# Attention + FFN kernel: weight rounding and exactness checks moved into the first attention pass, and the interleaving order of attention, layer-norm and FFN steps revised

A Trainium2 kernel in raw Bass, reviewed for correctness before it was run.

## The reference

~~~python
import numpy as np
import jax
import jax.numpy as jnp
def _softmax(x, axis=-1):
    return jax.nn.softmax(x, axis=axis)
def _gelu(x):
    return jax.nn.gelu(x, approximate=True)
def _silu(x):
    return jax.nn.silu(x)
def _sigmoid(x):
    return jax.nn.sigmoid(x)
def _layernorm(x, axis=-1, eps=1e-05):
    m = jnp.mean(x, axis=axis, keepdims=True)
    v = jnp.var(x, axis=axis, keepdims=True)
    return (x - m) / jnp.sqrt(v + eps)
def _scatter_add(tgt, idx, src, axis=0):
    return tgt.at[idx].add(src)
def _segment_sum(src, seg, n):
    return jax.ops.segment_sum(src, seg, n)
kernel_name = 'mk_xattn_ffn_d1_seqx_r4_3297f5'
def setup_inputs(seed: int=0):
    np.random.seed(seed)
    _w = jnp.asarray
    def _rec_inputs():
        import jax
        import jax.numpy as jnp
        _rk = jax.random.key(seed)
        x = 7.22e-05 + 1 * jax.random.normal(jax.random.fold_in(_rk, 1), (32, 256, 256), jnp.float32)
        _lenS = 256 - jax.random.randint(jax.random.fold_in(_rk, 7), (32,), 0, max(1, 256 // 4) + 1, jnp.int32)
        _lenS2 = 77 - jax.random.randint(jax.random.fold_in(_rk, 8), (32,), 0, max(1, 77 // 4) + 1, jnp.int32)
        _ctx_1024P = jax.random.normal(jax.random.fold_in(_rk, 11), (32, 16, 256), jnp.float32)
        _ctx_1024c = jax.random.dirichlet(jax.random.fold_in(_rk, 511), 0.3 * jnp.ones((16,), jnp.float32), (32, 77))
        _ctx_1024t = jnp.einsum('bsk,bkd->bsd', _ctx_1024c, _ctx_1024P)
        _ctx_1024t = _ctx_1024t * jax.lax.rsqrt(jnp.mean(jnp.square(_ctx_1024t)) + 1e-12) * 0.953939
        ctx_1024 = 4.13588e-05 + 0.999923 * (_ctx_1024t + 0.3 * jax.random.normal(jax.random.fold_in(_rk, 611), (32, 77, 256), jnp.float32))
        return (x, ctx_1024)
    x, ctx_1024 = _rec_inputs()
    def _L0_xattn_setup():
        import jax, jax.numpy as jnp
        import numpy as np
        B, T, D, H = (4, 512, 256, 8)
        HD = D // H
        def _heads(t):
            b, t_, _ = t.shape
            return t.reshape(b, t_, H, HD).transpose(0, 2, 1, 3)
        key = jax.random.key(seed)
        ks = jax.random.split(key, 10)
        s = 1.0 / np.sqrt(D)
        return {'x': jax.random.normal(ks[0], (B, T, D), jnp.float32), 'y': jax.random.normal(ks[1], (B, T, D), jnp.float32), 'Wq': jax.random.normal(ks[2], (D, D), jnp.float32) * s, 'bq': jnp.zeros((D,), jnp.float32), 'Wk': jax.random.normal(ks[3], (D, D), jnp.float32) * s, 'bk': jnp.zeros((D,), jnp.float32), 'Wv': jax.random.normal(ks[4], (D, D), jnp.float32) * s, 'bv': jnp.zeros((D,), jnp.float32), 'Wo': jax.random.normal(ks[5], (D, D), jnp.float32) * s, 'bo': jnp.zeros((D,), jnp.float32)}
    _L0_xattn_all = _L0_xattn_setup()
    _L0_xattn_in = {k: v for k, v in _L0_xattn_all.items() if k in ('Wq', 'bq', 'Wk', 'bk', 'Wv', 'bv', 'Wo', 'bo')}
    del _L0_xattn_all
    def _L0_ffn_setup():
        import jax, jax.numpy as jnp
        import numpy as np
        D_IN, D_HID = (256, 1024)
        def _ternary(key, shape):
            return jax.random.randint(key, shape, -1, 2).astype(jnp.float32)
        def _tlin(x, w, s):
            return jnp.einsum('bsi,oi->bso', x, w) * s
        key = jax.random.key(seed)
        ks = jax.random.split(key, 12)
        inv = lambda fan: 1.0 / np.sqrt(fan).astype(np.float32)
        return {'x': jax.random.normal(ks[0], (4, 512, D_IN), dtype=jnp.float32), 'w1_w': _ternary(ks[1], (D_HID, D_IN)), 'w1_s': jax.random.uniform(ks[2], (D_HID,), dtype=jnp.float32) * inv(D_IN), 'w2_w': _ternary(ks[3], (D_HID, D_IN)), 'w2_s': jax.random.uniform(ks[4], (D_HID,), dtype=jnp.float32) * inv(D_IN), 'h1_w': _ternary(ks[5], (D_HID, D_HID)), 'h1_s': jax.random.uniform(ks[6], (D_HID,), dtype=jnp.float32) * inv(D_HID), 'h2_w': _ternary(ks[7], (D_HID, D_HID)), 'h2_s': jax.random.uniform(ks[8], (D_HID,), dtype=jnp.float32) * inv(D_HID), 'w3_w': _ternary(ks[9], (D_IN, D_HID)), 'w3_s': jax.random.uniform(ks[10], (D_IN,), dtype=jnp.float32) * inv(D_HID)}
    _L0_ffn_all = _L0_ffn_setup()
    _L0_ffn_in = {k: v for k, v in _L0_ffn_all.items() if k in ('w1_w', 'w1_s', 'w2_w', 'w2_s', 'h1_w', 'h1_s', 'h2_w', 'h2_s', 'w3_w', 'w3_s')}
    del _L0_ffn_all
    return {'x': x, 'ctx_1024': ctx_1024, 'L0_xattn_Wq': _L0_xattn_in['Wq'], 'L0_xattn_bq': _L0_xattn_in['bq'], 'L0_xattn_Wk': _L0_xattn_in['Wk'], 'L0_xattn_bk': _L0_xattn_in['bk'], 'L0_xattn_Wv': _L0_xattn_in['Wv'], 'L0_xattn_bv': _L0_xattn_in['bv'], 'L0_xattn_Wo': _L0_xattn_in['Wo'], 'L0_xattn_bo': _L0_xattn_in['bo'], 'L0_ffn_w1_w': _L0_ffn_in['w1_w'], 'L0_ffn_w1_s': _L0_ffn_in['w1_s'], 'L0_ffn_w2_w': _L0_ffn_in['w2_w'], 'L0_ffn_w2_s': _L0_ffn_in['w2_s'], 'L0_ffn_h1_w': _L0_ffn_in['h1_w'], 'L0_ffn_h1_s': _L0_ffn_in['h1_s'], 'L0_ffn_h2_w': _L0_ffn_in['h2_w'], 'L0_ffn_h2_s': _L0_ffn_in['h2_s'], 'L0_ffn_w3_w': _L0_ffn_in['w3_w'], 'L0_ffn_w3_s': _L0_ffn_in['w3_s']}
def reference(x, ctx_1024, L0_xattn_Wq, L0_xattn_bq, L0_xattn_Wk, L0_xattn_bk, L0_xattn_Wv, L0_xattn_bv, L0_xattn_Wo, L0_xattn_bo, L0_ffn_w1_w, L0_ffn_w1_s, L0_ffn_w2_w, L0_ffn_w2_s, L0_ffn_h1_w, L0_ffn_h1_s, L0_ffn_h2_w, L0_ffn_h2_s, L0_ffn_w3_w, L0_ffn_w3_s):
    import jax
    import jax.numpy as jnp
    def _L0_xattn_ref(x, y, Wq, bq, Wk, bk, Wv, bv, Wo, bo):
        import jax, jax.numpy as jnp
        import numpy as np
        B, T, D, H = (4, 512, 256, 8)
        HD = D // H
        def _heads(t):
            b, t_, _ = t.shape
            return t.reshape(b, t_, H, HD).transpose(0, 2, 1, 3)
        Tq, Tk = (x.shape[1], y.shape[1])
        q = _heads(x @ Wq.T + bq)
        k = _heads(y @ Wk.T + bk)
        v = _heads(y @ Wv.T + bv)
        scale = 1.0 / np.sqrt(HD)
        logits = jnp.einsum('bhqd,bhkd->bhqk', q, k) * scale
        causal = jnp.triu(jnp.full((Tq, Tk), -jnp.inf, jnp.float32), k=1)
        logits = logits + causal
        attn = jax.nn.softmax(logits, axis=-1)
        ctx = jnp.einsum('bhqk,bhkd->bhqd', attn, v)
        ctx = ctx.transpose(0, 2, 1, 3).reshape(x.shape[0], Tq, D)
        out = ctx @ Wo.T + bo
        return out
    def _L0_ffn_ref(x, w1_w, w1_s, w2_w, w2_s, h1_w, h1_s, h2_w, h2_s, w3_w, w3_s):
        import jax, jax.numpy as jnp
        import numpy as np
        D_IN, D_HID = (256, 1024)
        def _ternary(key, shape):
            return jax.random.randint(key, shape, -1, 2).astype(jnp.float32)
        def _tlin(x, w, s):
            return jnp.einsum('bsi,oi->bso', x, w) * s
        h = jax.nn.silu(_tlin(x, w1_w, w1_s)) * _tlin(x, w2_w, w2_s)
        h = jax.nn.gelu(_tlin(h, h1_w, h1_s), approximate=False)
        h = jax.nn.gelu(_tlin(h, h2_w, h2_s), approximate=False)
        return _tlin(h, w3_w, w3_s)
    x = x + _L0_xattn_ref(_layernorm(x, axis=-1), ctx_1024, L0_xattn_Wq, L0_xattn_bq, L0_xattn_Wk, L0_xattn_bk, L0_xattn_Wv, L0_xattn_bv, L0_xattn_Wo, L0_xattn_bo)
    x = x + _L0_ffn_ref(_layernorm(x, axis=-1), L0_ffn_w1_w, L0_ffn_w1_s, L0_ffn_w2_w, L0_ffn_w2_s, L0_ffn_h1_w, L0_ffn_h1_s, L0_ffn_h2_w, L0_ffn_h2_s, L0_ffn_w3_w, L0_ffn_w3_s)
    return x
_drawn_inputs = setup_inputs
def setup_inputs(seed=0):
    import zlib
    import numpy as np
    out = dict(_drawn_inputs(seed))
    spreads = {'L0_xattn_bq': (0.0, 0.1),
     'L0_xattn_bk': (0.0, 0.1),
     'L0_xattn_bv': (0.0, 0.1),
     'L0_xattn_bo': (0.0, 0.1)}
    factors = {}
    for name, (base, spread) in spreads.items():
        noise = np.random.default_rng([zlib.crc32(name.encode()), seed]).standard_normal(out[name].shape)
        drawn = base * np.exp(spread * noise) if base else spread * noise
        out[name] = jnp.asarray(drawn.astype(out[name].dtype))
    for name, factor in factors.items():
        out[name] = (out[name] * factor).astype(out[name].dtype)
    return out
~~~

## The kernel before

This version passed the check below.

~~~python
from contextlib import ExitStack
import concourse.bass as bass
from concourse import mybir
F32 = mybir.dt.float32
F32R = mybir.dt.float32r
BF16 = mybir.dt.bfloat16
I32 = mybir.dt.int32
ALU = mybir.AluOpType
ACT = mybir.ActivationFunctionType
AX_X = mybir.AxisListType.X
P = 128
B, TQ, TK, D = 32, 256, 77, 256
H = 8
HD = D // H
HID = 1024
TILE = 512
NB = TILE // TQ
NT = B // NB
NQ = TILE // P
KD = D // P
KH = HID // P
HG = H // 4
G4 = 4 * TK
SCALE = float(HD) ** -0.5
EPS = 1e-5
MASKED = -3.0e38
CHUNK = 2048
STAGES = 6
ORDER = [
    ("L1", 0), ("T1", 0), ("L1", 1), ("KV", 0), ("L1", 2), ("Q", 0), ("L1", 3), ("S", 0),
    ("L1", 4), ("S", 1), ("L1", 5), ("S", 2), ("L1", 6), ("S", 3), ("L1", 7),
    ("EXP", 0), ("EXP", 1), ("EXP", 2), ("EXP", 3),
    ("L2", 0), ("L2", 1), ("L2", 2), ("PT", 0), ("L2", 3), ("PT", 1), ("PV", 0), ("L2", 4),
    ("PT", 2), ("L2", 5), ("PT", 3), ("L2", 6), ("PV", 1), ("SEED", 0), ("L2", 7),
    ("L3", 0), ("L3", 1), ("O", 0), ("L3", 2), ("LN2S", 0), ("L3", 3), ("LN2A", 0), ("L3", 4),
    ("T2", 0), ("L3", 5), ("LN1S", 0), ("L3", 6), ("LN1A", 0), ("L3", 7), ("CTX", 0),
    ("L4", 0), ("L4", 1),
]
FFN = ("L1", "L2", "L3", "L4")
NEXT = ("LN1S", "LN1A", "CTX")
def steps(ffn, att, nxt):
    return [(s, n) for s, n in ORDER if (ffn if s in FFN else nxt if s in NEXT else att)]
def build_kernel(nc, x, ctx_t, w_att, vectors, w1, w2, h1, h2, w3, out):
    x_tiles = x.rearrange("(t j p) d -> t p j d", j=NQ, p=P)
    out_tiles = out.rearrange("(t j p) d -> t p j d", j=NQ, p=P)
    ctx_tiles = ctx_t.rearrange("t p k c -> t p (k c)")
    with ExitStack() as es:
        def sem(name):
            return es.enter_context(nc.semaphore(name))
        slab_bytes = 211936
        es.enter_context(nc.sbuf_tensor("slab", [P, slab_bytes // 4], F32))
        base = nc.sbuf_base - slab_bytes
        top = [base]
        def put(name, shape, dt=F32, at=None):
            n = 4 if dt != BF16 else 2
            for s in shape[1:]:
                n *= s
            if at is None:
                at = top[0]
                top[0] += (n + 31) // 32 * 32
                assert top[0] <= base + slab_bytes, (name, top[0] - base)
            return nc.alloc_sbuf_tensor_at(name, shape, dt, offset=at), at
        w1_sb, _ = put("w1_sb", [P, KD, HID], F32R)
        w2_sb, _ = put("w2_sb", [P, KD, HID], F32R)
        h1_sb, _ = put("h1_sb", [P, KH, HID], F32R)
        h2_sb, _ = put("h2_sb", [P, KH, HID], F32R)
        w3_sb, _ = put("w3_sb", [P, KH, D], F32R)
        a_hi, a_hi_at = put("a_hi", [P, KH, TILE], F32R)
        a_lo, a_lo_at = put("a_lo", [P, KH, TILE], F32R)
        b_hi, b_hi_at = put("b_hi", [P, KH, TILE], F32R)
        b_lo, b_lo_at = put("b_lo", [P, KH, TILE], F32R)
        a_f32, _ = put("a_f32", [P, KH, TILE], at=a_lo_at)
        b_f32, _ = put("b_f32", [P, KH, TILE], at=b_lo_at)
        ln1_t, _ = put("ln1_t", [P, KD, TILE], at=b_lo_at)
        q_t, _ = put("q_t", [P, HG, TILE], at=b_lo_at + 4096)
        ctx_sb, _ = put("ctx_sb", [P, KD, NB * TK], at=b_lo_at + 8192)
        stage = [put(f"stage{i}", [P, CHUNK], at=[a_hi_at, a_lo_at, b_hi_at][i // 2] + 8192 * (i % 2))[0]
                 for i in range(STAGES)]
        ln2_hi, ln2_at = put("ln2_hi", [P, KD, TILE], F32R)
        ln2_lo, _ = put("ln2_lo", [P, KD, TILE], F32R)
        attn_t, _ = put("attn_t", [TK, H, TQ], at=ln2_at)
        w_att_sb, _ = put("w_att_sb", [P, 4, KD, D])
        wq_sb, wk_sb, wv_sb, wo_sb = (w_att_sb[:, i] for i in range(4))
        x_in, _ = put("x_in", [P, NQ, D])
        xln, _ = put("xln", [P, NQ, D])
        x1_keep, _ = put("x1_keep", [P, NQ, D])
        out_sb, _ = put("out_sb", [P, NQ, D])
        k_diag, _ = put("k_diag", [P, HG, NB, G4])
        v_sb, _ = put("v_sb", [TK, NB, D])
        probs, probs_at = put("probs", [P, NQ, H * TK])
        heads_t, _ = put("heads_t", [P, KD, TILE], at=probs_at)
        x1, _ = put("x1", [P, NQ, D], at=probs_at + 2 * H * TK * 4)
        ring = [put(f"ring{i}", [P, P])[0] for i in range(2)]
        id32, _ = put("id32", [P, P])
        id16, _ = put("id16", [P, P], BF16)
        mask16, _ = put("mask16", [P, TK], BF16)
        n_small = 4 * KH + 2 * KD
        vec, _ = put("vec", [P, n_small + 3 * D])
        s1_sb, s2_sb, h1s_sb, h2s_sb = (vec[:, KH * i:KH * (i + 1)] for i in range(4))
        bq_sb, bk_sb = (vec[:, 4 * KH + KD * i:4 * KH + KD * (i + 1)] for i in range(2))
        bo_sb, bv_sb, s3_sb = (vec[:, n_small + D * i:n_small + D * (i + 1)] for i in range(3))
        mx, _ = put("mx", [P, NQ, H])
        total, _ = put("total", [P, NQ, H])
        rtotal, _ = put("rtotal", [P, NQ, H])
        st = [put(f"st{i}", [P, NQ, 6])[0] for i in range(2)]
        mv = [put(f"mv{i}", [P, NQ, 2])[0] for i in range(2)]
        veps = [put(f"veps{i}", [P, NQ])[0] for i in range(2)]
        rstd = [put(f"rstd{i}", [P, NQ])[0] for i in range(2)]
        spare, _ = put("spare", [P, 1])
        eps, _ = put("eps", [P, NQ])
        minus_half, _ = put("minus_half", [P, NQ])
        inexact, _ = put("inexact", [P, 11])
        inexact_row, _ = put("inexact_row", [P, 1])
        ones, _ = put("ones", [P, 1])
        flag, _ = put("flag", [1, 1], I32)
        fb = es.enter_context(nc.psum_tensor("ffn_banks", [P, 4, 512], F32))
        ab = es.enter_context(nc.psum_tensor("att_banks", [P, 4, 512], F32))
        x_loaded, ctx_loaded, stored = sem("x_loaded"), sem("ctx_loaded"), sem("stored")
        att_w_loaded, vec_loaded = sem("att_w_loaded"), sem("vec_loaded")
        staged = [sem(f"staged{i}") for i in range(STAGES)]
        ring_loaded = [sem("ring_loaded0"), sem("ring_loaded1")]
        ring_used = sem("ring_used")
        const_set, consts_ready, kdiag_zero = sem("const_set"), sem("consts_ready"), sem("kdiag_zero")
        dve_consts = sem("dve_consts")
        rounded, checked, row_summed = sem("rounded"), sem("checked"), sem("row_summed")
        flag_summed, flag_ready = sem("flag_summed"), sem("flag_ready")
        ln_stats = [sem("ln1_stats"), sem("ln2_stats")]
        ln_mv = [sem("ln1_mv"), sem("ln2_mv")]
        ln_veps = [sem("ln1_veps"), sem("ln2_veps")]
        ln_rstd = [sem("ln1_rstd"), sem("ln2_rstd")]
        ln_ready = [sem("ln1_ready"), sem("ln2_ready")]
        t1_ready, ln1t_done, k_ready, v_ready = sem("t1_ready"), sem("ln1t_done"), sem("k_ready"), sem("v_ready")
        k_done, v_done, q_ready, q_done = sem("k_done"), sem("v_done"), sem("q_ready"), sem("q_done")
        s_ready, max_done, shifted, exp_done = sem("s_ready"), sem("max_done"), sem("shifted"), sem("exp_done")
        sum_done, rsum_done, probs_ready = sem("sum_done"), sem("rsum_done"), sem("probs_ready")
        pt_ready, pt_act_done, pt_dve_done = sem("pt_ready"), sem("pt_act_done"), sem("pt_dve_done")
        pv_ready, heads_done, o_ready = sem("pv_ready"), sem("heads_done"), sem("o_ready")
        x1_seeded, x1_done, x1_kept = sem("x1_seeded"), sem("x1_done"), sem("x1_kept")
        t2_ready, ln2hi_done, ln2t_done = sem("t2_ready"), sem("ln2hi_done"), sem("ln2t_done")
        gate_ready, up_ready, silu_done, up_used = sem("gate_ready"), sem("up_ready"), sem("silu_done"), sem("up_used")
        h1_hi_done, h1_done = sem("h1_hi_done"), sem("h1_done")
        l2_ready, gelu2_done, h2_done = sem("l2_ready"), sem("gelu2_done"), sem("h2_done")
        l3_ready, gelu3_done, h3_done = sem("l3_ready"), sem("gelu3_done"), sem("h3_done")
        l4_ready, out_scaled, out_ready = sem("l4_ready"), sem("out_scaled"), sem("out_ready")
        pieces = []
        for dram, kept, cols in ((w1, w1_sb, HID), (w2, w2_sb, HID), (h1, h1_sb, HID), (h2, h2_sb, HID), (w3, w3_sb, D)):
            k_piece = CHUNK // cols
            for k in range(0, dram.shape[1], k_piece):
                pieces.append((dram[:, k:k + k_piece].rearrange("p k n -> p (k n)"),
                               kept[:, k:k + k_piece].rearrange("p k n -> p (k n)")))
        NP = len(pieces)
        def general_chunks(step, n):
            if step == "L1":
                return [w[:, k, n * P:(n + 1) * P] for w in (w1, w2) for k in range(KD)]
            if step in ("L2", "L3"):
                w = h1 if step == "L2" else h2
                return [w[:, k, n * P:(n + 1) * P] for k in range(KH)]
            return [w3[:, k, c * P:(c + 1) * P] for _ in range(2) for c in range(KD) for k in range(KH)]
        CHUNKS = sum(len(general_chunks(s, n)) for s, n in ORDER if s in FFN)
        chunk_base = {}
        at = 0
        for s, n in ORDER:
            if s in FFN:
                chunk_base[s, n] = at
                at += len(general_chunks(s, n))
        block = es.enter_context(nc.Block())
        def whole_program(eng, one_pass):
            with eng.Fori(0, NT - 2) as f:
                one_pass(f, f + 1, True)
            one_pass(NT - 2, NT - 1, False)
            one_pass(NT - 1, None, False)
        @block.sync
        def _(sp):
            def load_x(t):
                src = x_tiles[t] if isinstance(t, int) else x_tiles[bass.ds(t, 1)].rearrange("a p j d -> (a p) j d")
                sp.dma_start(x_in[:], src).then_inc(x_loaded, 16)
            def load_ctx(t):
                src = ctx_tiles[t] if isinstance(t, int) else ctx_tiles[bass.ds(t, 1)].rearrange("a p c -> (a p) c")
                sp.dma_start(ctx_sb[:].rearrange("p k c -> p (k c)"), src).then_inc(ctx_loaded, 16)
            def load_piece(c):
                if c >= STAGES:
                    sp.wait_ge(checked, c - STAGES + 1)
                sp.dma_start(stage[c % STAGES][:], pieces[c][0]).then_inc(staged[c % STAGES], 16)
            def one_pass(f, a, nxt, general):
                for step, n in steps(f is not None, a is not None, nxt):
                    if step in FFN and general:
                        for i, src in enumerate(general_chunks(step, n)):
                            c = chunk_base[step, n] + i
                            sp.wait_ge(ring_used, CHUNKS * f + c + 1)
                            sp.dma_start(ring[c % 2][:], src).then_inc(ring_loaded[c % 2], 16)
                    if step == "SEED" and nxt:
                        sp.wait_ge(x1_seeded, a + 1)
                        load_x(a + 1)
                    if step == "CTX":
                        if f is None:
                            sp.wait_ge(v_ready, a + 1)
                        else:
                            sp.wait_ge(l3_ready, KH * f + KH)
                        load_ctx(a + 1)
                    if step == "L4" and n == 1:
                        sp.wait_ge(out_ready, 2 * f + 4)
                        dst = out_tiles[f] if isinstance(f, int) else out_tiles[bass.ds(f, 1)].rearrange("a p j d -> (a p) j d")
                        sp.dma_start(dst, out_sb[:]).then_inc(stored, 16)
            load_x(0)
            sp.dma_start(vec[:], vectors).then_inc(vec_loaded, 16)
            load_ctx(0)
            sp.dma_start(w_att_sb[:], w_att).then_inc(att_w_loaded, 16)
            for c in range(STAGES):
                load_piece(c)
            one_pass(None, 0, True, False)
            for c in range(STAGES, NP):
                load_piece(c)
            sp.wait_ge(flag_ready, 1)
            count = sp.value_load(flag[0:1, 0:1], min_val=0, max_val=1 << 23)
            with sp.If(count > 0):
                whole_program(sp, lambda f, a, nxt: one_pass(f, a, nxt, True))
            with sp.Else():
                whole_program(sp, lambda f, a, nxt: one_pass(f, a, nxt, False))
            sp.wait_ge(stored, 16 * (NT + 1))
        @block.tensor
        def _(pe):
            def product(psum, w_sb, rows, hi, lo, ready, base_n, w_is_moving=False):
                for k in range(rows):
                    if ready is not None:
                        pe.wait_ge(ready, base_n + k + 1)
                    for part, x_ap in enumerate((hi(k), lo(k))):
                        left, right = (x_ap, w_sb(k)) if w_is_moving else (w_sb(k), x_ap)
                        mm = nc.tensor.matmul(psum, left, right, start=(k == 0 and part == 0),
                                              stop=(k == rows - 1 and part == 1))
                return mm
            def product_general(psum, c, f, rows, hi, lo, ready, base_n, w_is_moving=False):
                for k in range(rows):
                    if ready is not None:
                        pe.wait_ge(ready, base_n + k + 1)
                    pe.wait_ge(ring_loaded[(c + k) % 2], (16 * (CHUNKS // 2)) * f + 16 * ((c + k) // 2 + 1))
                    for part, x_ap in enumerate((hi(k).bitcast(F32), lo(k).bitcast(F32))):
                        w_ap = ring[(c + k) % 2][:]
                        left, right = (x_ap, w_ap) if w_is_moving else (w_ap, x_ap)
                        mm = nc.tensor.matmul(psum, left, right, start=(k == 0 and part == 0),
                                              stop=(k == rows - 1 and part == 1))
                    mm.then_inc(ring_used, 1)
                return mm
            def signal(sem_, general):
                if general:
                    nc.tensor.drain().then_inc(sem_, 1)
            def one_pass(f, a, nxt, general):
                for step, n in steps(f is not None, a is not None, nxt):
                    c0 = chunk_base.get((step, n))
                    if step == "L1":
                        if n == 0:
                            pe.wait_ge(ln2t_done, f + 1)
                        if n == 1:
                            pe.wait_ge(out_scaled, 2 * f + 2)
                        for i, (w_sb, used, ready) in enumerate(((w1_sb, silu_done, gate_ready), (w2_sb, up_used, up_ready))):
                            if n >= 2:
                                pe.wait_ge(used, KH * f + n - 1)
                            bank = fb[:, 2 * (n % 2) + i, :]
                            hi, lo = (lambda k: ln2_hi[:, k, :]), (lambda k: ln2_lo[:, k, :])
                            if general:
                                product_general(bank, c0 + KD * i, f, KD, hi, lo, None, 0)
                                signal(ready, general)
                            else:
                                product(bank, lambda k: w_sb[:, k, n * P:(n + 1) * P], KD, hi, lo, None, 0).then_inc(ready, 1)
                    if step in ("L2", "L3"):
                        w_sb, src_hi, src_lo, h_done, ready, own = (
                            (h1_sb, a_hi, a_lo, h1_done, l2_ready, gelu2_done) if step == "L2"
                            else (h2_sb, b_hi, b_lo, h2_done, l3_ready, gelu3_done))
                        if n == 0 and step == "L2":
                            pe.wait_ge(silu_done, KH * f + KH - 1)
                        if n == 0 and step == "L3":
                            pe.wait_ge(gelu2_done, KH * f + KH - 3)
                        if n >= 4:
                            pe.wait_ge(own, KH * f + n - 3)
                        hi, lo = (lambda k: src_hi[:, k, :]), (lambda k: src_lo[:, k, :])
                        wait_h = h_done if n == 0 else None
                        bank = fb[:, n % 4, :]
                        if general:
                            product_general(bank, c0, f, KH, hi, lo, wait_h, KH * f)
                            signal(ready, general)
                        else:
                            product(bank, lambda k: w_sb[:, k, n * P:(n + 1) * P], KH, hi, lo, wait_h, KH * f).then_inc(ready, 1)
                    if step == "L4":
                        if n == 0:
                            pe.wait_ge(gelu3_done, KH * f + KH - 1)
                        for i in range(2):
                            j = 2 * n + i
                            hi, lo = (lambda k: a_hi[:, k, j * P:(j + 1) * P]), (lambda k: a_lo[:, k, j * P:(j + 1) * P])
                            wait_h = h3_done if j == 0 else None
                            if general:
                                for h in range(KD):
                                    product_general(fb[:, 2 + n, i * D + h * P:i * D + (h + 1) * P], c0 + (KD * i + h) * KH,
                                                    f, KH, hi, lo, wait_h if h == 0 else None, KH * f, w_is_moving=True)
                            else:
                                mm = product(fb[:, 2 + n, i * D:(i + 1) * D], lambda k: w3_sb[:, k, :], KH, hi, lo,
                                             wait_h, KH * f, w_is_moving=True)
                        if general:
                            signal(l4_ready, general)
                        else:
                            mm.then_inc(l4_ready, 1)
                    if step == "T1":
                        pe.wait_ge(ln_ready[0], a + 1)
                        for k in range(KD):
                            for j in range(NQ):
                                mm = nc.tensor.transpose(ab[:, k, j * P:(j + 1) * P], xln[:, j, k * P:(k + 1) * P], id32[:])
                        mm.then_inc(t1_ready, 1)
                    if step == "KV":
                        pe.wait_ge(ctx_loaded, 16 * (a + 1))
                        for m in range(HG):
                            for k in range(KD):
                                mm = nc.tensor.matmul(ab[:, 2, m * NB * TK:(m + 1) * NB * TK], wk_sb[:, k, m * P:(m + 1) * P],
                                                      ctx_sb[:, k, :], start=(k == 0), stop=(k == KD - 1))
                        mm.then_inc(k_ready, 1)
                        for b in range(NB):
                            for k in range(KD):
                                mm = nc.tensor.matmul(ab[0:TK, 3, b * D:(b + 1) * D], ctx_sb[:, k, b * TK:(b + 1) * TK],
                                                      wv_sb[:, k, :], start=(k == 0), stop=(k == KD - 1))
                        mm.then_inc(v_ready, 1)
                    if step == "Q":
                        pe.wait_ge(ln1t_done, a + 1)
                        for m in range(HG):
                            for k in range(KD):
                                mm = nc.tensor.matmul(ab[:, m, :], wq_sb[:, k, m * P:(m + 1) * P], ln1_t[:, k, :],
                                                      start=(k == 0), stop=(k == KD - 1))
                        mm.then_inc(q_ready, 1)
                    if step == "S":
                        if n == 0:
                            pe.wait_ge(q_done, a + 1)
                            pe.wait_ge(k_done, a + 1)
                            pe.wait_ge(v_done, a + 1)
                        if n >= 2:
                            pe.wait_ge(shifted, NQ * a + n - 1)
                        pair = 2 if n % 2 == 0 else 0
                        first_block = n % (TQ // P) == 0
                        for g in range(HG):
                            mm = nc.tensor.matmul(ab[:, pair + g, 0:G4], q_t[:, g, n * P:(n + 1) * P],
                                                  k_diag[:, g, n // (TQ // P), :], start=True, stop=not first_block)
                            if first_block:
                                mm = nc.tensor.matmul(ab[:, pair + g, 0:G4].rearrange("p (h c) -> p h c", h=4), id16[:],
                                                      mask16[:].unsqueeze(1).broadcast_to([P, 4, TK]), start=False, stop=True)
                        mm.then_inc(s_ready, 1)
                    if step == "PT":
                        pe.wait_ge(probs_ready, NQ * a + n + 1)
                        if n == 3:
                            pe.wait_ge(heads_done, NB * a + 1)
                        pair = (2, 0, 0, 2)[n]
                        for h in range(H):
                            mm = nc.tensor.transpose(ab[0:TK, pair + h // 4, (h % 4) * P:(h % 4 + 1) * P],
                                                     probs[:, n, h * TK:(h + 1) * TK], id32[:])
                        mm.then_inc(pt_ready, 1)
                    if step == "PV":
                        pe.wait_ge(pt_act_done, NQ * a + 2 * n + 2)
                        pe.wait_ge(pt_dve_done, NQ * a + 2 * n + 2)
                        bank = (2, 0)[n]
                        for g in range(HG):
                            for h in range(4):
                                mm = nc.tensor.matmul(ab[HD * h:HD * (h + 1), bank, g * TQ:(g + 1) * TQ],
                                                      v_sb[:, n, (4 * g + h) * HD:(4 * g + h + 1) * HD],
                                                      attn_t[:, 4 * g + h, :], start=True, stop=True)
                        mm.then_inc(pv_ready, 1)
                    if step == "O":
                        pe.wait_ge(heads_done, NB * a + NB)
                        for j in range(NQ):
                            for k in range(KD):
                                mm = nc.tensor.matmul(ab[:, 2 + j // 2, (j % 2) * D:(j % 2 + 1) * D],
                                                      heads_t[:, k, j * P:(j + 1) * P], wo_sb[:, k, :],
                                                      start=(k == 0), stop=(k == KD - 1))
                        mm.then_inc(o_ready, 1)
                    if step == "T2":
                        pe.wait_ge(ln_ready[1], a + 1)
                        for k in range(KD):
                            for j in range(NQ):
                                mm = nc.tensor.transpose(ab[:, k, j * P:(j + 1) * P], xln[:, j, k * P:(k + 1) * P], id32[:])
                        mm.then_inc(t2_ready, 1)
            pe.wait_ge(consts_ready, 1)
            pe.wait_ge(att_w_loaded, 16)
            pe.wait_ge(kdiag_zero, 1)
            one_pass(None, 0, True, False)
            pe.wait_ge(row_summed, 1)
            nc.tensor.matmul(fb[0:1, 0, 0:1], inexact_row[:], ones[:], start=True, stop=True).then_inc(flag_summed, 1)
            pe.wait_ge(flag_ready, 1)
            count = pe.value_load(flag[0:1, 0:1], min_val=0, max_val=1 << 23)
            with pe.If(count > 0):
                whole_program(pe, lambda f, a, nxt: one_pass(f, a, nxt, True))
            with pe.Else():
                whole_program(pe, lambda f, a, nxt: one_pass(f, a, nxt, False))
        @block.scalar
        def _(act):
            def one_pass(f, a, nxt):
                for step, n in steps(f is not None, a is not None, nxt):
                    if step == "L1" and n == 0:
                        act.wait_ge(x1_done, f + 1)
                        act.wait_ge(out_ready, 2 * f + 2)
                        nc.scalar.copy(x1_keep[:], x1[:]).then_inc(x1_kept, 1)
                    if step == "L1":
                        act.wait_ge(gate_ready, KH * f + n + 1)
                        nc.scalar.activation(a_f32[:, n, :], fb[:, 2 * (n % 2), :], ACT.Silu,
                                             scale=s1_sb[:, n:n + 1]).then_inc(silu_done, 1)
                    if step in ("L2", "L3"):
                        f32, hi, scale, ready, done = ((b_f32, b_hi, h1s_sb, l2_ready, gelu2_done) if step == "L2"
                                                       else (a_f32, a_hi, h2s_sb, l3_ready, gelu3_done))
                        act.wait_ge(ready, KH * f + n + 1)
                        nc.scalar.activation(f32[:, n, :], fb[:, n % 4, :], ACT.Gelu, scale=scale[:, n:n + 1])
                        nc.scalar.activation(hi[:, n, :], fb[:, n % 4, :], ACT.Gelu, scale=scale[:, n:n + 1]).then_inc(done, 1)
                    if step == "KV":
                        act.wait_ge(k_ready, a + 1)
                        for g in range(HG):
                            for h in range(4):
                                rows = slice(HD * h, HD * (h + 1))
                                op = nc.scalar.activation(
                                    k_diag[rows, g, :, h * TK:(h + 1) * TK],
                                    ab[rows, 2, g * NB * TK:(g + 1) * NB * TK].rearrange("p (b c) -> p b c", b=NB),
                                    ACT.Identity, bias=bk_sb[rows, g:g + 1])
                        op.then_inc(k_done, 1)
                    if step == "Q":
                        act.wait_ge(q_ready, a + 1)
                        for g in range(HG):
                            op = nc.scalar.activation(q_t[:, g, :], ab[:, g, :], ACT.Identity, bias=bq_sb[:, g:g + 1])
                        op.then_inc(q_done, 1)
                    if step == "EXP":
                        act.wait_ge(shifted, NQ * a + n + 1)
                        nc.scalar.activation(probs[:, n, :], probs[:, n, :], ACT.Exp, scale=SCALE).then_inc(exp_done, 1)
                    if step == "PT":
                        act.wait_ge(pt_ready, NQ * a + n + 1)
                        q0 = (n % 2) * P
                        nc.scalar.copy(attn_t[:, 0:4, q0:q0 + P],
                                       ab[0:TK, (2, 0, 0, 2)[n], :].rearrange("p (h q) -> p h q", h=4)).then_inc(pt_act_done, 1)
                    if step == "PV":
                        act.wait_ge(pv_ready, NB * a + n + 1)
                        nc.scalar.copy(heads_t[:, :, n * TQ:(n + 1) * TQ],
                                       ab[:, (2, 0)[n], :].rearrange("p (g q) -> p g q", g=HG)).then_inc(heads_done, 1)
                    if step == "T2":
                        act.wait_ge(t2_ready, a + 1)
                        nc.scalar.copy(ln2_hi[:], ab[:, 0:2, :]).then_inc(ln2hi_done, 1)
            act.wait_ge(vec_loaded, 16)
            act.wait_ge(kdiag_zero, 1)
            one_pass(None, 0, True)
            for c in range(NP):
                act.wait_ge(staged[c % STAGES], 16 * (c // STAGES + 1))
                nc.scalar.copy(pieces[c][1], stage[c % STAGES][:]).then_inc(rounded, 1)
            whole_program(act, one_pass)
        @block.vector
        def _(dve):
            def ln_stats_of(src, i, a):
                for j in range(NQ):
                    op = nc.vector.bn_stats(st[i][:, j, :], src[:, j, :])
                op.then_inc(ln_stats[i], 1)
                dve.wait_ge(ln_stats[i], a + 1)
                nc.vector.memset(spare[:], 0.0)
                for j in range(NQ):
                    op = nc.vector.bn_aggr(mv[i][:, j, :], st[i][:, j, :])
                op.then_inc(ln_mv[i], 1)
            def ln_apply(src, i, a):
                dve.wait_ge(ln_rstd[i], a + 1)
                for j in range(NQ):
                    op = nc.vector.tensor_scalar(xln[:, j, :], src[:, j, :], mv[i][:, j, 0:1], rstd[i][:, j:j + 1],
                                                 ALU.subtract, ALU.mult)
                op.then_inc(ln_ready[i], 1)
            def soften(n, a):
                p = probs[:, n, :].rearrange("p (h c) -> p h c", h=H)
                dve.wait_ge(exp_done, NQ * a + n + 1)
                nc.vector.tensor_reduce(total[:, n, :], p, AX_X, ALU.add).then_inc(sum_done, 1)
                dve.wait_ge(sum_done, NQ * a + n + 1)
                nc.vector.reciprocal(rtotal[:, n, :], total[:, n, :]).then_inc(rsum_done, 1)
                dve.wait_ge(rsum_done, NQ * a + n + 1)
                nc.vector.tensor_tensor(p, p, rtotal[:, n, :].unsqueeze(2).broadcast_to([P, H, TK]), ALU.mult)\
                    .then_inc(probs_ready, 1)
            def one_pass(f, a, nxt):
                for step, n in steps(f is not None, a is not None, nxt):
                    if step == "L1":
                        dve.wait_ge(up_ready, KH * f + n + 1)
                        dve.wait_ge(silu_done, KH * f + n + 1)
                        nc.vector.scalar_tensor_tensor(out=a_f32[:, n, :], in0=fb[:, 2 * (n % 2) + 1, :], scalar=s2_sb[:, n:n + 1],
                                                       in1=a_f32[:, n, :], op0=ALU.mult, op1=ALU.mult).then_inc(up_used, 1)
                        dve.wait_ge(up_used, KH * f + n + 1)
                        nc.vector.tensor_copy(a_hi[:, n, :], a_f32[:, n, :]).then_inc(h1_hi_done, 1)
                        dve.wait_ge(h1_hi_done, KH * f + n + 1)
                        nc.vector.tensor_tensor(a_lo[:, n, :], a_f32[:, n, :], a_hi[:, n, :].bitcast(F32), ALU.subtract)\
                            .then_inc(h1_done, 1)
                    if step in ("L2", "L3"):
                        f32, hi, lo, ready, done = ((b_f32, b_hi, b_lo, gelu2_done, h2_done) if step == "L2"
                                                    else (a_f32, a_hi, a_lo, gelu3_done, h3_done))
                        dve.wait_ge(ready, KH * f + n + 1)
                        nc.vector.tensor_tensor(lo[:, n, :], f32[:, n, :], hi[:, n, :].bitcast(F32), ALU.subtract).then_inc(done, 1)
                    if step == "L4":
                        dve.wait_ge(l4_ready, 2 * f + n + 1)
                        if n == 0:
                            dve.wait_ge(stored, 16 * f + 16)
                        nc.vector.tensor_tensor(out_sb[:, 2 * n:2 * n + 2, :],
                                                fb[:, 2 + n, :].rearrange("p (j d) -> p j d", j=2),
                                                s3_sb.unsqueeze(1).broadcast_to([P, 2, D]), ALU.mult).then_inc(out_scaled, 1)
                    if step == "T1":
                        dve.wait_ge(t1_ready, a + 1)
                        nc.vector.tensor_copy(ln1_t[:], ab[:, 0:2, :]).then_inc(ln1t_done, 1)
                    if step == "KV":
                        dve.wait_ge(v_ready, a + 1)
                        nc.vector.tensor_tensor(v_sb[:], ab[0:TK, 3, :].rearrange("p (b d) -> p b d", b=NB),
                                                bv_sb[0:TK].unsqueeze(1).broadcast_to([TK, NB, D]), ALU.add).then_inc(v_done, 1)
                    if step == "S":
                        pair = 2 if n % 2 == 0 else 0
                        scores = ab[:, pair:pair + 2, 0:G4].rearrange("p g (h c) -> p g h c", h=4)
                        dve.wait_ge(s_ready, NQ * a + n + 1)
                        m = mx[:, n, :].rearrange("p (g h) -> p g h", g=HG)
                        nc.vector.tensor_reduce(m, scores, AX_X, ALU.max).then_inc(max_done, 1)
                        dve.wait_ge(max_done, NQ * a + n + 1)
                        if n == 2 and not (isinstance(a, int) and a == 0):
                            dve.wait_ge(x1_kept, a)
                        nc.vector.tensor_tensor(probs[:, n, :].rearrange("p (g h c) -> p g h c", g=HG, h=4), scores,
                                                m.unsqueeze(3).broadcast_to([P, HG, 4, TK]), ALU.subtract).then_inc(shifted, 1)
                    if step == "EXP":
                        soften(n, a)
                    if step == "PT":
                        dve.wait_ge(pt_ready, NQ * a + n + 1)
                        q0 = (n % 2) * P
                        nc.vector.tensor_copy(attn_t[:, 4:8, q0:q0 + P],
                                              ab[0:TK, (2, 0, 0, 2)[n] + 1, :].rearrange("p (h q) -> p h q", h=4))\
                            .then_inc(pt_dve_done, 1)
                    if step == "O":
                        dve.wait_ge(o_ready, a + 1)
                        dve.wait_ge(x1_seeded, a + 1)
                        nc.vector.tensor_tensor(x1[:], ab[:, 2:4, :].rearrange("p c (j d) -> p (c j) d", d=D), x1[:], ALU.add)\
                            .then_inc(x1_done, 1)
                    if step == "LN2S":
                        dve.wait_ge(x1_done, a + 1)
                        ln_stats_of(x1, 1, a)
                    if step == "LN2A":
                        ln_apply(x1, 1, a)
                    if step == "T2":
                        dve.wait_ge(ln2hi_done, a + 1)
                        nc.vector.tensor_tensor(ln2_lo[:], ab[:, 0:2, :], ln2_hi[:].bitcast(F32), ALU.subtract).then_inc(ln2t_done, 1)
                    if step == "LN1S":
                        dve.wait_ge(x_loaded, 16 * (a + 2))
                        ln_stats_of(x_in, 0, a + 1)
                    if step == "LN1A":
                        ln_apply(x_in, 0, a + 1)
            nc.vector.memset(ones[:], 1.0).then_inc(out_scaled, 2)
            nc.vector.memset(eps[:], EPS)
            nc.vector.memset(minus_half[:], -0.5).then_inc(dve_consts, 1)
            nc.vector.memset(flag[:], 0).then_inc(ring_used, 2)
            nc.vector.memset(inexact_row[:], 0.0).then_inc(stored, 16)
            nc.vector.memset(k_diag[:], 0.0).then_inc(kdiag_zero, 1)
            dve.wait_ge(x_loaded, 16)
            ln_stats_of(x_in, 0, 0)
            ln_apply(x_in, 0, 0)
            dve.wait_ge(vec_loaded, 16)
            one_pass(None, 0, True)
            for c in range(NP):
                dve.wait_ge(rounded, c + 1)
                nc.vector.scalar_tensor_tensor(out=stage[c % STAGES][:], in0=stage[c % STAGES][:], scalar=1.0,
                                               in1=pieces[c][1].bitcast(F32), op0=ALU.mult, op1=ALU.not_equal,
                                               accum_out=inexact[:, c:c + 1]).then_inc(checked, 1)
            dve.wait_ge(checked, NP)
            nc.vector.tensor_reduce(inexact_row[:], inexact[:], AX_X, ALU.add).then_inc(row_summed, 1)
            dve.wait_ge(flag_summed, 1)
            nc.vector.tensor_copy(flag[:], fb[0:1, 0, 0:1]).then_inc(flag_ready, 1)
            whole_program(dve, one_pass)
        @block.gpsimd
        def _(pool):
            def rstd_of(i, a):
                pool.wait_ge(ln_mv[i], a + 1)
                nc.gpsimd.tensor_tensor(veps[i][:], mv[i][:, :, 1], eps[:], ALU.add).then_inc(ln_veps[i], 1)
                pool.wait_ge(ln_veps[i], a + 1)
                nc.gpsimd.tensor_tensor(rstd[i][:], veps[i][:], minus_half[:], ALU.pow).then_inc(ln_rstd[i], 1)
            def one_pass(f, a, nxt):
                for step, n in steps(f is not None, a is not None, nxt):
                    if step == "SEED":
                        pool.wait_ge(pt_ready, NQ * a + NQ)
                        if not (isinstance(a, int) and a == 0):
                            pool.wait_ge(x1_kept, a)
                        nc.gpsimd.tensor_tensor(x1[:], x_in[:], bo_sb.unsqueeze(1).broadcast_to([P, NQ, D]), ALU.add)\
                            .then_inc(x1_seeded, 1)
                    if step == "LN2S":
                        rstd_of(1, a)
                    if step == "LN1S":
                        rstd_of(0, a + 1)
                    if step == "L4":
                        half = slice(2 * n, 2 * n + 2)
                        pool.wait_ge(out_scaled, 2 * f + n + 3)
                        if n == 0:
                            pool.wait_ge(x1_kept, f + 1)
                        nc.gpsimd.tensor_tensor(out_sb[:, half, :], out_sb[:, half, :], x1_keep[:, half, :], ALU.add)\
                            .then_inc(out_ready, 1)
            nc.gpsimd.memset(id32[:], 0.0).then_inc(const_set, 1)
            nc.gpsimd.memset(mask16[:], 0.0).then_inc(const_set, 1)
            pool.wait_ge(const_set, 2)
            nc.gpsimd.affine_select(out=id32[:], in_=id32[:], compare_op=ALU.not_equal, fill=1.0, base=0,
                                    pattern=[[-1, P]], channel_multiplier=1).then_inc(const_set, 1)
            nc.gpsimd.affine_select(out=mask16[:], in_=mask16[:], compare_op=ALU.is_ge, fill=MASKED, base=0,
                                    pattern=[[-1, TK]], channel_multiplier=1).then_inc(out_ready, 2)
            pool.wait_ge(const_set, 3)
            pool.wait_ge(out_ready, 2)
            nc.gpsimd.tensor_copy(id16[:], id32[:]).then_inc(consts_ready, 1)
            pool.wait_ge(dve_consts, 1)
            rstd_of(0, 0)
            pool.wait_ge(vec_loaded, 16)
            one_pass(None, 0, True)
            whole_program(pool, one_pass)
def kernel(**inputs):
    import numpy as np
    import concourse.bacc as bacc
    from concourse import mybir as mb
    from concourse.bass_utils import run_bass_kernel_spmd
    def rows(name):
        w = np.asarray(inputs[name]).T
        return np.ascontiguousarray(w.reshape(-1, P, w.shape[1]).transpose(1, 0, 2))
    def per_feature(name):
        return np.asarray(inputs[name]).reshape(-1, P).T
    def over_rows(name):
        v = np.asarray(inputs[name])
        return np.broadcast_to(v, (P, v.shape[0]))
    ctx = np.asarray(inputs["ctx_1024"]).reshape(NT, NB * TK, KD, P)
    arrays = {
        "x": np.ascontiguousarray(np.asarray(inputs["x"]).reshape(B * TQ, D)),
        "ctx_t": np.ascontiguousarray(ctx.transpose(0, 3, 2, 1)),
        "w_att": np.ascontiguousarray(np.stack([rows("L0_xattn_" + n) for n in ("Wq", "Wk", "Wv", "Wo")], axis=1)),
        "vectors": np.ascontiguousarray(np.concatenate(
            [per_feature("L0_ffn_" + n) for n in ("w1_s", "w2_s", "h1_s", "h2_s")]
            + [per_feature("L0_xattn_" + n) for n in ("bq", "bk")]
            + [over_rows("L0_xattn_" + n) for n in ("bo", "bv")] + [over_rows("L0_ffn_w3_s")], axis=1)),
        "w1": rows("L0_ffn_w1_w"), "w2": rows("L0_ffn_w2_w"), "h1": rows("L0_ffn_h1_w"),
        "h2": rows("L0_ffn_h2_w"), "w3": rows("L0_ffn_w3_w"),
    }
    nc = bacc.Bacc("TRN2", target_bir_lowering=False, num_devices=1)
    dram = {f"in_{k}": v for k, v in arrays.items()}
    args = {k: nc.dram_tensor(f"in_{k}", v.shape, mb.dt.from_np(v.dtype), kind="ExternalInput").ap() for k, v in arrays.items()}
    out = nc.dram_tensor("out_0", (B * TQ, D), mb.dt.float32, kind="ExternalOutput").ap()
    build_kernel(nc, **args, out=out)
    result = run_bass_kernel_spmd(nc, [dram], core_ids=[0])
    return result.results[0]["out_0"].reshape(B, TQ, D)
~~~

## The change

The kernel pipelines the FFN of one tile against the attention of the next. The first pass has no FFN work, and the eleven weight pieces used to be rounded to float32r and checked only after that pass. The change spreads those `PREP` steps through the first pass, so the weight DMAs, ScalarE rounding copies and VectorE checks fill idle time. It also moves `S 3`, `PV 0`, `O`, `LN2A`, `T2` and `LN1A` within `ORDER`, so the matmul stream waits less on attention results.

~~~diff
--- before.py
+++ after.py
@@ -27,20 +27,30 @@
 CHUNK = 2048
 STAGES = 6
 ORDER = [
     ("L1", 0), ("T1", 0), ("L1", 1), ("KV", 0), ("L1", 2), ("Q", 0), ("L1", 3), ("S", 0),
-    ("L1", 4), ("S", 1), ("L1", 5), ("S", 2), ("L1", 6), ("S", 3), ("L1", 7),
+    ("L1", 4), ("S", 1), ("L1", 5), ("S", 2), ("L1", 6), ("L1", 7), ("S", 3),
     ("EXP", 0), ("EXP", 1), ("EXP", 2), ("EXP", 3),
-    ("L2", 0), ("L2", 1), ("L2", 2), ("PT", 0), ("L2", 3), ("PT", 1), ("PV", 0), ("L2", 4),
+    ("L2", 0), ("L2", 1), ("L2", 2), ("PT", 0), ("L2", 3), ("PT", 1), ("L2", 4), ("PV", 0),
     ("PT", 2), ("L2", 5), ("PT", 3), ("L2", 6), ("PV", 1), ("SEED", 0), ("L2", 7),
-    ("L3", 0), ("L3", 1), ("O", 0), ("L3", 2), ("LN2S", 0), ("L3", 3), ("LN2A", 0), ("L3", 4),
-    ("T2", 0), ("L3", 5), ("LN1S", 0), ("L3", 6), ("LN1A", 0), ("L3", 7), ("CTX", 0),
-    ("L4", 0), ("L4", 1),
+    ("L3", 0), ("O", 0), ("L3", 1), ("L3", 2), ("LN2S", 0), ("L3", 3), ("L3", 4), ("LN2A", 0),
+    ("L3", 5), ("LN1S", 0), ("L3", 6), ("L3", 7), ("T2", 0), ("CTX", 0), ("L4", 0), ("LN1A", 0),
+    ("L4", 1),
 ]
 FFN = ("L1", "L2", "L3", "L4")
+PREP_AFTER = {("T1", 0): 1, ("Q", 0): 2, ("S", 0): 1, ("S", 1): 1, ("S", 3): 1,
+              ("EXP", 3): 2, ("PT", 1): 1, ("PT", 3): 1, ("LN2S", 0): 1}
 NEXT = ("LN1S", "LN1A", "CTX")
 def steps(ffn, att, nxt):
     return [(s, n) for s, n in ORDER if (ffn if s in FFN else nxt if s in NEXT else att)]
+def first_steps():
+    found, c = [], 0
+    for s in steps(False, True, True):
+        found.append(s)
+        for _ in range(PREP_AFTER.get(s, 0)):
+            found.append(("PREP", c))
+            c += 1
+    return found
 def build_kernel(nc, x, ctx_t, w_att, vectors, w1, w2, h1, h2, w3, out):
     x_tiles = x.rearrange("(t j p) d -> t p j d", j=NQ, p=P)
     out_tiles = out.rearrange("(t j p) d -> t p j d", j=NQ, p=P)
     ctx_tiles = ctx_t.rearrange("t p k c -> t p (k c)")
@@ -181,14 +191,16 @@
                 if c >= STAGES:
                     sp.wait_ge(checked, c - STAGES + 1)
                 sp.dma_start(stage[c % STAGES][:], pieces[c][0]).then_inc(staged[c % STAGES], 16)
             def one_pass(f, a, nxt, general):
-                for step, n in steps(f is not None, a is not None, nxt):
+                for step, n in steps(True, a is not None, nxt) if f is not None else first_steps():
                     if step in FFN and general:
                         for i, src in enumerate(general_chunks(step, n)):
                             c = chunk_base[step, n] + i
                             sp.wait_ge(ring_used, CHUNKS * f + c + 1)
                             sp.dma_start(ring[c % 2][:], src).then_inc(ring_loaded[c % 2], 16)
+                    if step == "PREP" and n + STAGES < NP:
+                        load_piece(n + STAGES)
                     if step == "SEED" and nxt:
                         sp.wait_ge(x1_seeded, a + 1)
                         load_x(a + 1)
                     if step == "CTX":
@@ -207,10 +219,8 @@
             sp.dma_start(w_att_sb[:], w_att).then_inc(att_w_loaded, 16)
             for c in range(STAGES):
                 load_piece(c)
             one_pass(None, 0, True, False)
-            for c in range(STAGES, NP):
-                load_piece(c)
             sp.wait_ge(flag_ready, 1)
             count = sp.value_load(flag[0:1, 0:1], min_val=0, max_val=1 << 23)
             with sp.If(count > 0):
                 whole_program(sp, lambda f, a, nxt: one_pass(f, a, nxt, True))
@@ -243,9 +253,9 @@
             def signal(sem_, general):
                 if general:
                     nc.tensor.drain().then_inc(sem_, 1)
             def one_pass(f, a, nxt, general):
-                for step, n in steps(f is not None, a is not None, nxt):
+                for step, n in steps(True, a is not None, nxt) if f is not None else first_steps():
                     c0 = chunk_base.get((step, n))
                     if step == "L1":
                         if n == 0:
                             pe.wait_ge(ln2t_done, f + 1)
@@ -385,9 +395,12 @@
                 whole_program(pe, lambda f, a, nxt: one_pass(f, a, nxt, False))
         @block.scalar
         def _(act):
             def one_pass(f, a, nxt):
-                for step, n in steps(f is not None, a is not None, nxt):
+                for step, n in steps(True, a is not None, nxt) if f is not None else first_steps():
+                    if step == "PREP":
+                        act.wait_ge(staged[n % STAGES], 16 * (n // STAGES + 1))
+                        nc.scalar.copy(pieces[n][1], stage[n % STAGES][:]).then_inc(rounded, 1)
                     if step == "L1" and n == 0:
                         act.wait_ge(x1_done, f + 1)
                         act.wait_ge(out_ready, 2 * f + 2)
                         nc.scalar.copy(x1_keep[:], x1[:]).then_inc(x1_kept, 1)
@@ -433,11 +446,8 @@
                         nc.scalar.copy(ln2_hi[:], ab[:, 0:2, :]).then_inc(ln2hi_done, 1)
             act.wait_ge(vec_loaded, 16)
             act.wait_ge(kdiag_zero, 1)
             one_pass(None, 0, True)
-            for c in range(NP):
-                act.wait_ge(staged[c % STAGES], 16 * (c // STAGES + 1))
-                nc.scalar.copy(pieces[c][1], stage[c % STAGES][:]).then_inc(rounded, 1)
             whole_program(act, one_pass)
         @block.vector
         def _(dve):
             def ln_stats_of(src, i, a):
@@ -464,9 +474,14 @@
                 dve.wait_ge(rsum_done, NQ * a + n + 1)
                 nc.vector.tensor_tensor(p, p, rtotal[:, n, :].unsqueeze(2).broadcast_to([P, H, TK]), ALU.mult)\
                     .then_inc(probs_ready, 1)
             def one_pass(f, a, nxt):
-                for step, n in steps(f is not None, a is not None, nxt):
+                for step, n in steps(True, a is not None, nxt) if f is not None else first_steps():
+                    if step == "PREP":
+                        dve.wait_ge(rounded, n + 1)
+                        nc.vector.scalar_tensor_tensor(out=stage[n % STAGES][:], in0=stage[n % STAGES][:], scalar=1.0,
+                                                       in1=pieces[n][1].bitcast(F32), op0=ALU.mult, op1=ALU.not_equal,
+                                                       accum_out=inexact[:, n:n + 1]).then_inc(checked, 1)
                     if step == "L1":
                         dve.wait_ge(up_ready, KH * f + n + 1)
                         dve.wait_ge(silu_done, KH * f + n + 1)
                         nc.vector.scalar_tensor_tensor(out=a_f32[:, n, :], in0=fb[:, 2 * (n % 2) + 1, :], scalar=s2_sb[:, n:n + 1],
@@ -542,13 +557,8 @@
             ln_stats_of(x_in, 0, 0)
             ln_apply(x_in, 0, 0)
             dve.wait_ge(vec_loaded, 16)
             one_pass(None, 0, True)
-            for c in range(NP):
-                dve.wait_ge(rounded, c + 1)
-                nc.vector.scalar_tensor_tensor(out=stage[c % STAGES][:], in0=stage[c % STAGES][:], scalar=1.0,
-                                               in1=pieces[c][1].bitcast(F32), op0=ALU.mult, op1=ALU.not_equal,
-                                               accum_out=inexact[:, c:c + 1]).then_inc(checked, 1)
             dve.wait_ge(checked, NP)
             nc.vector.tensor_reduce(inexact_row[:], inexact[:], AX_X, ALU.add).then_inc(row_summed, 1)
             dve.wait_ge(flag_summed, 1)
             nc.vector.tensor_copy(flag[:], fb[0:1, 0, 0:1]).then_inc(flag_ready, 1)
@@ -560,9 +570,9 @@
                 nc.gpsimd.tensor_tensor(veps[i][:], mv[i][:, :, 1], eps[:], ALU.add).then_inc(ln_veps[i], 1)
                 pool.wait_ge(ln_veps[i], a + 1)
                 nc.gpsimd.tensor_tensor(rstd[i][:], veps[i][:], minus_half[:], ALU.pow).then_inc(ln_rstd[i], 1)
             def one_pass(f, a, nxt):
-                for step, n in steps(f is not None, a is not None, nxt):
+                for step, n in steps(True, a is not None, nxt) if f is not None else first_steps():
                     if step == "SEED":
                         pool.wait_ge(pt_ready, NQ * a + NQ)
                         if not (isinstance(a, int) and a == 0):
                             pool.wait_ge(x1_kept, a)
~~~

## The check

The check is the build for the chip, then a run in the instruction-level simulator with its race detector on. The run must end, and the outputs must be finite and agree with the reference within bounds. The ways it can end:

A. it passes
B. a data race: two accesses to the same memory (SBUF, PSUM or DRAM) that nothing orders, a PSUM bank conflict among them
C. a semaphore race: a wait that different increments can meet, or an increment or clear that is not ordered with a wait and can change what the wait sees
D. deadlock or hang: instructions wait on each other for ever, whether the build finds the cycle, the simulator stops, or the run times out
E. NaN or inf turns up in an output or on the way
F. wrong values: finite, but they differ from the reference by more than the check allows
G. a read of memory that was never written or still holds another tile's data, or an access out of bounds
H. the build refuses the kernel: no space, an operand or instruction that the hardware rules do not allow, or a check of the builder such as low-precision accumulation
I. the chip stops the program with an error

## The review, before the run

The engines are ordered by hand-written semaphores. The risks are a cycle among waits, or an aliased buffer or PSUM bank whose protection depended on the old step order.

**PREP counts.** The pieces are w1 1, w2 1, h1 4, h2 4 and w3 1, so NP = 11. `PREP_AFTER` sums to 1+2+1+1+1+2+1+1+1 = 11, and every key is a non-FFN step. TensorE and GpSimd match no branch on `PREP`, and `chunk_base.get` returns None. `n + STAGES < NP` issues loads for pieces 6 to 10 only.

**PREP waits.** Loads 6 to 10 wait for `checked` 1 to 5, and VectorE reaches the fifth check after `S 1`. SP reaches its `x1_seeded` wait only after those loads, and the seed needs all four `PT` steps, which come later. ScalarE's `PREP` waits only on `staged`. VectorE's `PREP` 1 and 2 need `rounded` 3, so ScalarE must have passed KV and Q. Those need `ln1t_done` from VectorE's T1, which is already behind it. `PREP` 5 precedes EXP on both engines. `PREP` 6 and 7 follow `EXP 3` on both. `PREP` 10 needs `staged[4]` at 32, and that load needs only `checked` 5. No cycle.

**Stage slots.** The reload of slot c%6 waits for the check of piece c−6, which followed its rounding copy. For a reloaded slot `staged[i]` reaches 16, then 32, and the second DMA is issued after the first wait was met. The stages lie over `a_hi`, `a_lo` and `b_hi`. First-pass attention uses `b_lo` (`ln1_t`, `q_t`, `ctx_sb`), the ln2 region and `probs`, so nothing overlaps. The first FFN write to `a_f32` waits for `gate_ready`. TensorE issues that only after `flag_ready`, which follows `dve.wait_ge(checked, NP)`. The same chain orders TensorE's weight reads.

**`xln`.** This is the tensor the reorder endangers most. `LN2A` writes it, `T2` reads it, `LN1A` overwrites it. `T2` still precedes `LN1A`, and VectorE's own `T2` step waits for `ln2hi_done`, which follows `t2_ready`. `LN2A` follows VectorE's T1 wait on `t1_ready`.

**Attention banks.** `S 3` waits for `shifted` 2. `PT 0` waits for `probs_ready` 1, which VectorE issues after all four shifts. `S 3` directly before `EXP 0` is the adjacency the old first pass already had. `PV 0` still precedes `PT 2` and carries the waits that free banks 0 and 1. `PT 3` waits for `heads_done`. `O` waits for `heads_done` 2, behind `PV 1`'s copy wait. `T2` overwrites banks 0 and 1 after that. The next T1 is behind `L1 0`'s `ln2t_done` wait. KV's banks 2 and 3 are free because `ln_ready[1]` follows `x1_done`.

**FFN banks.** FFN steps keep their relative order. `L4 0` before `LN1A` only adds a VectorE step between the two scalings, and `L1 1` still waits `out_scaled` ≥ 2f+2.

**Aliases in the loop.** `L2 0` to `L2 3` overwrite `ln1_t` and `q_t` after `l2_ready`, which TensorE issues behind Q and `S 3`. `L2 4` overwrites `ctx_sb` after KV. `load_ctx` waits `l3_ready` ≥ 8f+8. `attn_t` over ln2 is written after `pt_ready`, behind `L1 7`. `x1` over `probs` keeps its `x1_kept` waits.

**Deadlock in the loop.** The store needs `out_ready` 2f+4, hence VectorE's `L4 1`, behind `LN1A`. That needs Pool's `LN1S`, VectorE's `LN1S` and `x_loaded` 16(a+2). SP issued that load at `SEED`, earlier in its own stream. `L4 0` on TensorE sits behind `T2`, whose `ln_ready[1]` comes from `LN2A` after `L3 4`. VectorE finishes `L3 7` before it waits for `T2`.

**Tail passes.** `steps(True, ...)` drops the NEXT steps, and in the last pass all attention. `PREP` appears only with `f is None`. The general branch keeps `chunk_base`, and ternary weights give count 0.

**Numerics, space and operands.** The instructions, tensors and semaphores are the same, and only their order changes.

The place deserving least trust is `T2`/`CTX`/`L4 0`/`LN1A`, where `xln`, banks 0 and 1 and the store chain meet. Each is closed by a wait above.

Chances: A 93%, B 2.5%, C 0.5%, D 2%, E 0.3%, F 0.7%, G 0.4%, H 0.4%, I 0.2%.

Forecast: A.

## The result

The version passed the check.

## Which parts matter

Each of these was run through the same check:

- the change without its part at lines 247 to 389 (from `for step, n in steps(f is not None, a is not None, nxt):`) of the kernel before: deadlocked ("DeadlockException: Deadlock detected! / simulate(): machine quiescent with 68 timeline(s) still parked — deadlock: /   core 0 I-120: parked on SemWait { wait: SyncWait { sync_type: semaphore, id: 119, ant_name: Some("checked"), wait_mode: sem_ge_imm, wait_value: Some(1), wait_reg: None }, receive_overhead_ns: 0 }")
- the change without its part at lines 437 to 468 (from `for c in range(NP):`) of the kernel before: deadlocked ("DeadlockException: Deadlock detected! / simulate(): machine quiescent with 24 timeline(s) still parked — deadlock: /   core 0 I-120: parked on SemWait { wait: SyncWait { sync_type: semaphore, id: 119, ant_name: Some("checked"), wait_mode: sem_ge_imm, wait_value: Some(1), wait_reg: None }, receive_overhead_ns: 0 }")
- the change without its part at lines 546 to 564 (from `for c in range(NP):`) of the kernel before: failed with a data race ("RaceCondition: Single-core race (core 0) / READ(stage0_63) without proper synchronization with prior op WRITE(stage0_63) which is DVE instruction #85, but this READ is only synchronized with DVE instructions through #79. / Prior Instruction I-7023 : DVE TensorScalarPtr wait:S[rounded]>=1 out=[dt.float32@stage0_63_set:[[2048, 128], [1, 2048]], dt.float32@inexact_102_set:[[11, 128], [1, 1]]] in=[dt.float32@stage0_63_set:[[2048, 128], [1, 2048]], 1, dt.float32@w1_sb_49_set:[[2048, 128], [1, 2048]]] op0=AluOpType.mult reverse0=False op1=AluOpType.not_equal r")

## Why

The first pass now carries the eleven weight pieces as `PREP` steps. `first_steps()` gives every engine the same list, and the `PREP_AFTER` values sum to 11, which equals NP. The three runs with a part left out show that, on ScalarE and VectorE, the in-pass work and the removal of the old trailing loops belong together.

**Rounding copies on ScalarE (lines 247 to 389 left out).** The left-out part holds TensorE's loop line and ScalarE's loop with its `PREP` body. TensorE's line is inert, since no TensorE branch matches `PREP`. ScalarE's old trailing loop stays removed, so no instruction raises `rounded`.

VectorE meets its `PREP` 0 after T1 and waits `dve.wait_ge(rounded, n + 1)`. SP meets `PREP` 0 at the same place and calls `load_piece(6)`, which waits `sp.wait_ge(checked, c - STAGES + 1)`, that is 1. VectorE holds `checked` and is itself waiting on ScalarE, which has no copy to issue. The tool shows SP's wait: "checked", value 1.

**Checks on VectorE (lines 437 to 468 left out).** ScalarE regains its trailing loop, but VectorE has neither an in-pass check nor a trailing one. SP again parks at `load_piece(6)` for a `checked` that no code raises. Further on, ScalarE's `PREP` 6 waits for `staged[0]` at 32, before its restored loop is reached.

**Stage slots (lines 546 to 564 left out).** GpSimd's line is inert. VectorE keeps the in-pass checks and regains the trailing loop, so it checks every piece twice.

Counted from one, with the waits left out, VectorE issues 19 instructions in the preamble and 65 in the first pass. The trailing check of piece 0 is then #85, which fits the printed operands (`stage0`, `w1_sb`, `rounded` ≥ 1). The next user of stage 0 is the trailing check of piece 6. Its wait, `rounded` ≥ 7, was met long before, so nothing orders it after #85. The last wait that told VectorE of its own progress is LN1A's `ln_rstd`, which reaches the last `bn_aggr` of LN1S, #79.

In the passing version the same pair is ordered. The check of piece 0 raises `checked`, SP reloads the slot, `staged[0]` reaches 32, ScalarE copies and `rounded` reaches 7. The `rounded` wait protects the slot only while a reload stands between the two checks.

**Hand-over to the loop.** `dve.wait_ge(checked, NP)` precedes `row_summed` and `flag_ready`, and TensorE waits for `flag_ready`. Rounded weights are therefore complete before the first FFN product, and the aliased `a_hi`, `a_lo` and `b_hi` are free by then.

**Reordered steps (by reading; no part was run alone).**
- `xln`: T2 stays ahead of LN1A, and VectorE's T2 step waits `ln2hi_done`, which follows TensorE's transposes. Placing LN1A before T2 would leave VectorE's write unordered against that read (not run).
- Banks 0 and 1: `PV 0` stays ahead of `PT 2`, and its `pt_act_done` and `pt_dve_done` waits cover both copies of `PT 1`. Swapping the two would let `PT 2` overwrite banks still being copied (not run).
- Store chain: `out_ready` needs `L4 1` behind LN1A. That needs `x_loaded`, which SP issued at SEED, earlier in its stream.

The runs do not test any single move in `ORDER` or any other `PREP` placement. They do not show whether the kernel got faster. Ternary weights should give a count of 0, so the general branch is not shown executing.

## On a chip

The PSUM page says two engines on one bank and quadrant at once raise an error and return wrong data on the chip; by the code the same semaphores prevent this, but no chip run is shown. The float32r rounding, the ScalarE functions and any gain in time are also unmeasured on silicon here.

## The review in hindsight

The forecast was right. The deciding step was the pair "PREP waits" and "Stage slots". The first placed the `checked` waits, the `staged` wait of `PREP` 10 and several `rounded` waits against the steps of the other engines. The second stated the chain that makes slot reuse safe: "The reload of slot c%6 waits for the check of piece c−6, which followed its rounding copy."

The runs with parts left out break just these links. Two of them remove the producer of `rounded` or `checked`, and one adds a second check with no reload in between.

The review also named `xln` as the tensor the reorder endangers most and closed it with VectorE's `ln2hi_done` wait. No run tests that argument by itself, but the pass agrees with it. One gap is that it gave no separate argument for the `rounded` waits of `PREP` 0, 3, 4, 8 and 9; by reading they hold too, since VectorE has by then issued what ScalarE needs to reach each copy.

## What to carry to other kernels

When a load, convert and check loop is moved into another step list, each producer and consumer must exist exactly once across all engines. A missing one can leave another engine, here the loader, parked on a counter that nobody raises. A duplicated one can pass its waits at once, because a monotonic counter is already high, and touch a reused buffer unordered. Follow the whole ring (check, reload, copy, check) with numbers rather than each wait alone.
